# A change to a kernel

A Trainium2 kernel in Tile for eight cores. Each change is traced through the code before it is run; then its result is given, and at the end why.

## The inputs

From the reference program:

~~~python
kernel_name = 'mk_adj_ffn_d1_adj_r2_c25afa'
~~~

The reference program's inputs, by name, type and shape, before any split over the cores:

~~~text
x: bfloat16 [16, 512, 128]
adj: bfloat16 [512, 512]
L0_gnn_alpha_train: bfloat16 [512]
L0_gnn_w: bfloat16 [128, 128]
L0_gnn_d: bfloat16 [128]
L0_gnn_fc_in_w: bfloat16 [128, 128]
L0_gnn_fc_in_b: bfloat16 [128]
L0_ffn_router_w: bfloat16 [8, 128]
L0_ffn_w1: bfloat16 [8, 128, 128]
L0_ffn_b1: bfloat16 [8, 128]
L0_ffn_w2: bfloat16 [8, 128, 128]
L0_ffn_b2: bfloat16 [8, 128]
~~~

## The kernel

This version passes the check below.

~~~python
from math import comb
import concourse.bass as bass
import concourse.tile as tile
from concourse import mybir
BF = mybir.dt.bfloat16
F32 = mybir.dt.float32
ACT = mybir.ActivationFunctionType
OP = mybir.AluOpType
AX = mybir.AxisListType
ET = mybir.EngineType
NB = 2
NT = 4
D = 128
N = 512
E = 8
STEPS = 8
DT = 1.0 / STEPS
S = 1.0 - DT
KAP = 0.25
def input_shard_spec():
    return {"x": (("core_a", "core_b", "hbm"), None, None)}
def kernel(tc, ins, outs):
    nc = tc.nc
    with (
        tc.sbuf_pool(name="sb", bufs=1) as sb,
        tc.sbuf_pool(name="hp", bufs=6) as hp,
        tc.psum_pool(name="ps", bufs=8) as ps,
    ):
        with tc.manual_schedule(engines={ET.PE, ET.DVE, ET.Activation, ET.Pool, ET.SP}):
            body(tc, nc, ins, outs[0], sb, hp, ps)
def body(tc, nc, ins, out, sb, hp, ps):
    V, A, P, PE, SY = nc.vector, nc.scalar, nc.gpsimd, nc.tensor, nc.sync
    groups = [list(range(8))]
    def bank(shape, dt, name):
        return ps.tile(shape, dt, name=name, tag="bank")
    def T(shape, dt, name):
        return sb.tile(shape, dt, name=name)
    warm = T([128, 512], BF, "warm")
    V.memset(warm[:], 0.0)
    ident = T([128, 128], BF, "ident")
    P.memset(ident[:], 0.0)
    P.affine_select(out=ident[:], in_=ident[:], compare_op=OP.not_equal, fill=1.0, base=0,
                    pattern=[[-1, 128]], channel_multiplier=1)
    mhalf = T([128, NT], F32, "mhalf")
    P.memset(mhalf[:], -0.5)
    gw = T([128, 1], F32, "gw")
    A.activation(gw[:], warm[:, 0:1], ACT.Gelu)
    xs = [T([128, NT, D], BF, f"xs{b}") for b in range(NB)]
    adjn = [T([128, 2, N], BF, f"adjn{h}") for h in range(2)]
    alpha_r = T([128, N], BF, "alpha_r")
    alpha_c = T([128, NT], BF, "alpha_c")
    wn = T([128, D], BF, "wn")
    Fn = T([128, D], BF, "Fn")
    dcol = T([128, 1], BF, "dcol")
    bcol = T([128, 1], BF, "bcol")
    rw = T([E, D], BF, "rw")
    b1n = T([E, D], BF, "b1n")
    b2n = T([E, D], BF, "b2n")
    w1 = T([128, E, D], BF, "w1")
    w2 = T([128, E, D], BF, "w2")
    adjv = ins["adj"][:, :].rearrange("(p t) m -> p t m", t=NT)
    al = ins["L0_gnn_alpha_train"]
    SY.dma_start(out=wn[:], in_=ins["L0_gnn_w"][:, :])
    SY.dma_start(out=xs[0][:], in_=ins["x"][0].rearrange("(p t) d -> p t d", t=NT))
    SY.dma_start(out=dcol[:], in_=ins["L0_gnn_d"][:].rearrange("(p o) -> p o", o=1))
    SY.dma_start(out=adjn[0][:], in_=adjv[:, 0:2])
    SY.dma_start(out=alpha_r[:], in_=al[:].unsqueeze(0).to_broadcast([128, N]))
    SY.dma_start(out=adjn[1][:], in_=adjv[:, 2:4])
    SY.dma_start(out=Fn[:], in_=ins["L0_gnn_fc_in_w"][:, :])
    SY.dma_start(out=bcol[:], in_=ins["L0_gnn_fc_in_b"][:].rearrange("(p o) -> p o", o=1))
    SY.dma_start(out=alpha_c[:], in_=al[:].rearrange("(p t) -> p t", t=NT))
    SY.dma_start(out=xs[1][:], in_=ins["x"][1].rearrange("(p t) d -> p t d", t=NT))
    SY.dma_start(out=rw[:], in_=ins["L0_ffn_router_w"][:, :])
    SY.dma_start(out=b1n[:], in_=ins["L0_ffn_b1"][:, :])
    SY.dma_start(out=b2n[:], in_=ins["L0_ffn_b2"][:, :])
    SY.dma_start(out=w1[:], in_=ins["L0_ffn_w1"][:, :, :].rearrange("e d f -> d e f"))
    SY.dma_start(out=w2[:], in_=ins["L0_ffn_w2"][:, :, :].rearrange("e d f -> d e f"))
    vpid = nc.vector.partition_id()
    pwm = bank([128, 512], F32, "warmps")
    for i in range(6):
        PE.matmul(pwm[:], lhsT=warm[:, 0:128], rhs=warm[:], start=True, stop=True)
    sc = {}
    for nm, c in (("2s", 2 * S), ("s", S), ("s2", S * S), ("2s2", 2 * S * S), ("s4", S ** 4)):
        sc[nm] = T([128, 128], BF, "sc" + nm)
        V.tensor_scalar(sc[nm][:], ident[:], c, None, OP.mult)
    sP = T([128, 4, 128], BF, "sP")
    for i in range(4):
        V.tensor_scalar(sP[:, i], ident[:], S ** (i + 1), None, OP.mult)
    sI = T([128, 8, 128], F32, "sI")
    for i in range(8):
        V.tensor_scalar(sI[:, i], ident[:], S ** (i + 1), None, OP.mult)
    def ln_stats(src, nm):
        st = T([128, NT, 6], F32, nm + "st")
        mv = T([128, NT, 2], F32, nm + "mv")
        for t in range(NT):
            V.bn_stats(st[:, t], src[:, t])
        for t in range(NT):
            V.bn_aggr(mv[:, t], st[:, t])
        ve = T([128, NT], F32, nm + "ve")
        V.tensor_scalar(ve[:], mv[:, :, 1], 1e-5, None, OP.add)
        rs = T([128, NT], F32, nm + "rs")
        P.tensor_tensor(rs[:], ve[:], mhalf[:], OP.pow)
        return mv, rs
    def ln_apply(src, dst, mv, rs, add, nm):
        sh = T([128, NT], F32, nm + "sh")
        V.scalar_tensor_tensor(sh[:], mv[:, :, 0], -1.0, rs[:], OP.mult, OP.mult)
        if add:
            V.tensor_scalar(sh[:], sh[:], add, None, OP.add)
        for t in range(NT):
            if t % 2:
                A.activation(dst[:, t], src[:, t], ACT.Identity, scale=rs[:, t:t + 1], bias=sh[:, t:t + 1])
            else:
                V.tensor_scalar(dst[:, t], src[:, t], rs[:, t:t + 1], sh[:, t:t + 1], OP.mult, OP.add)
    x0 = [T([128, NT, D], BF, f"x0{b}") for b in range(NB)]
    KT = [[T([128, NT, 128], BF, f"KT{j}{b}") for b in range(NB)] for j in range(3)]
    K1 = [T([128, NT, D], BF, f"K1{b}") for b in range(NB)]
    mv0, rs0 = ln_stats(xs[0], "a0")
    def tposes(src, nm):
        pt = bank([128, NT, 128], BF, nm)
        for t in range(NT):
            PE.transpose(pt[:, t], src[:, t], ident[:])
        return pt
    dc = T([128, 1], F32, "dc")
    V.tensor_scalar(dc[:], dcol[:], 0.0, 1.0, OP.max, OP.min)
    pw = bank([128, 128], BF, "pw")
    PE.transpose(pw[:], wn[:], ident[:])
    wT = T([128, 128], BF, "wT")
    A.mul(wT[:], pw[:], DT)
    dwT = T([128, 128], BF, "dwT")
    V.tensor_scalar(dwT[:], pw[:], dc[:], None, OP.mult)
    Rb = T([128, 4, 128], BF, "Rb")
    Vb = T([128, 8, 128], BF, "Vb")
    p1 = bank([128, 4, 128], F32, "p1")
    PE.matmul(p1[:, 0], lhsT=wT[:], rhs=dwT[:], start=True, stop=True)
    A.copy(Rb[:, 0], p1[:, 0])
    V.tensor_tensor(Vb[:, 0], p1[:, 0], sI[:, 0], OP.add)
    a_t = T([128, NT, 128], BF, "a_t")
    A.activation(a_t[:].rearrange("p t q -> p q t"), alpha_r[:].rearrange("p (q t) -> p q t", t=NT),
                 ACT.Tanh, scale=0.5)
    a_r = T([128, NT, 128], BF, "a_r")
    V.tensor_scalar(a_r[:], a_t[:], DT / 4, DT / 4, OP.mult, OP.add)
    PE.matmul(p1[:, 1], lhsT=Rb[:, 0], rhs=Rb[:, 0], start=True, stop=False)
    PE.matmul(p1[:, 1], lhsT=sc["2s"][:], rhs=Rb[:, 0], start=False, stop=True)
    A.copy(Rb[:, 1], p1[:, 1])
    def Mn(nt, mt):
        return adjn[nt // 2][:, nt % 2].rearrange("p (q t) -> p t q", t=NT)[:, mt]
    Bt = T([128, NT, NT, 128], BF, "Bt")
    def bt_build(nt):
        pt = bank([128, NT, 128], BF, "btp")
        for mt in range(NT):
            PE.transpose(pt[:, mt], Mn(nt, mt), ident[:])
        V.tensor_tensor(Bt[:, :, nt], pt[:], a_r[:, nt:nt + 1].to_broadcast([128, NT, 128]), OP.mult)
    for nt in range(2):
        V.tensor_tensor(Mn(nt, nt), Mn(nt, nt), ident[:], OP.subtract)
    for nt in range(2):
        bt_build(nt)
    PE.matmul(p1[:, 2], lhsT=Rb[:, 0], rhs=Rb[:, 1], start=True, stop=False)
    PE.matmul(p1[:, 2], lhsT=sc["s"][:], rhs=Rb[:, 1], start=False, stop=False)
    PE.matmul(p1[:, 2], lhsT=sc["s2"][:], rhs=Rb[:, 0], start=False, stop=True)
    PE.matmul(p1[:, 3], lhsT=Rb[:, 1], rhs=Rb[:, 1], start=True, stop=False)
    PE.matmul(p1[:, 3], lhsT=sc["2s2"][:], rhs=Rb[:, 1], start=False, stop=True)
    A.copy(Rb[:, 2:4], p1[:, 2:4])
    ln_apply(xs[0], x0[0], mv0, rs0, KAP, "a0")
    V.tensor_tensor(Vb[:, 1:4], p1[:, 1:4], sI[:, 1:4], OP.add)
    for nt in range(2, 4):
        V.tensor_tensor(Mn(nt, nt), Mn(nt, nt), ident[:], OP.subtract)
    for nt in range(2, 4):
        bt_build(nt)
    p5 = bank([128, 4, 128], F32, "p5")
    PE.matmul(p5[:], lhsT=Rb[:, 3], rhs=Rb[:], start=True, stop=False)
    PE.matmul(p5[:], lhsT=sc["s4"][:], rhs=Rb[:], start=False, stop=False)
    PE.matmul(p5[:], lhsT=Rb[:, 3], rhs=sP[:], start=False, stop=True)
    pk0 = tposes(x0[0], "k0t0")
    A.copy(KT[0][0][:], pk0[:])
    def k1_mm(b):
        pk = bank([128, NT, D], F32, f"pk{b}")
        for nt in range(NT):
            for mt in range(NT):
                PE.matmul(pk[:, nt], lhsT=Bt[:, mt, nt], rhs=x0[b][:, mt], start=mt == 0, stop=mt == NT - 1)
        A.copy(K1[b][:], pk[:])
    def k1t(b):
        pt = tposes(K1[b], f"k1t{b}")
        V.tensor_copy(KT[1][b][:], pt[:])
    def k2_mm(b):
        pk = bank([128, N], F32, f"pkk{b}")
        for mt in range(NT):
            PE.matmul(pk[:], lhsT=K1[b][:, mt], rhs=Bt[:, mt].rearrange("p n q -> p (n q)"),
                      start=mt == 0, stop=mt == NT - 1)
        A.copy(KT[2][b][:].rearrange("p n q -> p (n q)"), pk[:])
    a_c = T([128, NT], F32, "a_c")
    A.activation(a_c[:], alpha_c[:], ACT.Tanh, scale=0.5)
    V.tensor_scalar(a_c[:], a_c[:], DT / 4, DT / 4, OP.mult, OP.add)
    acb = a_c[:].unsqueeze(2).to_broadcast([128, NT, 64])
    Xa = T([128, NT, 64], BF, "Xa")
    Xb = T([128, NT, 64], BF, "Xb")
    Xc = T([128, NT, 64], BF, "Xc")
    V.tensor_tensor(Xa[:], Bt[:].rearrange("p t n q -> p t (n q)")[:, :, bass.ds(vpid * 64, 64)], acb, OP.mult)
    def lmulBt(X, nm):
        pt = bank([128, NT, 64], F32, nm)
        for mt in range(NT):
            for it in range(NT):
                PE.matmul(pt[:, mt], lhsT=Mn(it, mt), rhs=X[:, it], start=it == 0, stop=it == NT - 1)
        return pt
    k1_mm(0)
    V.tensor_tensor(Vb[:, 4:8], p5[:], sI[:, 4:8], OP.add)
    p_ = lmulBt(Xa, "xb")
    V.tensor_tensor(Xb[:], p_[:], acb, OP.mult)
    fst = T([128, 6], F32, "fst")
    fmv = T([128, 2], F32, "fmv")
    V.bn_stats(fst[:], Fn[:])
    V.bn_aggr(fmv[:], fst[:])
    fb = T([128, 1], F32, "fb")
    V.scalar_tensor_tensor(fb[:], bcol[:], 1.0 / (D * KAP), fmv[:, 0:1], OP.mult, OP.subtract)
    Fs = {}
    for c in sorted({comb(8, k) for k in range(9)}):
        Fs[c] = T([128, 128], BF, f"Fs{c}")
        V.tensor_scalar(Fs[c][:], Fn[:], fb[:], float(c) / DT, OP.add, OP.mult)
    cI = {}
    for c in sorted({comb(k + m, k) for k in range(8) for m in range(8 - k)}):
        cI[c] = T([128, 128], BF, f"cI{c}")
        V.tensor_scalar(cI[c][:], ident[:], float(c), -float(c) / D, OP.mult, OP.add)
    G = T([128, 9, 128], BF, "G")
    def Vp(n):
        return ident[:] if n == 0 else Vb[:, n - 1]
    def gmm(pt, k):
        for m in range(8 - k):
            PE.matmul(pt, lhsT=cI[comb(k + m, k)][:], rhs=Vp(m), start=m == 0, stop=False)
        PE.matmul(pt, lhsT=Fs[comb(8, k)][:], rhs=Vp(8 - k), start=k == 8, stop=True)
    k1t(0)
    k2_mm(0)
    p_ = lmulBt(Xb, "xc")
    A.copy(Xc[:], p_[:])
    mv1, rs1 = ln_stats(xs[1], "a1")
    ln_apply(xs[1], x0[1], mv1, rs1, KAP, "a1")
    C3 = T([128, NT, 8, 64], BF, "C3")
    with tc.collective(replica_groups=groups, shared_outs=[C3[:]], sems=1) as cc:
        (r0,) = cc.sems
        inc = cc.remote_dma_broadcast_einops(C3[:].rearrange("p t r c -> p t (r c)"), Xc[:],
                                             remote_sem=r0, repeat="R p t c -> S p t (R c)")
        cc.wait_inc(r0, inc, acquire=[C3[:]])
    g8 = bank([128, 128], F32, "g8")
    gmm(g8[:], 8)
    A.mul(G[:, 8], g8[:], DT)
    gh = bank([128, 4, 128], F32, "gh1")
    for k in (7, 6, 5, 4):
        gmm(gh[:, k - 4], k)
    A.mul(G[:, 4:8], gh[:], DT)
    pk1 = tposes(x0[1], "k0t1")
    A.copy(KT[0][1][:], pk1[:])
    k1_mm(1)
    gl = bank([128, 4, 128], F32, "gh0")
    for k in (3, 2, 1, 0):
        gmm(gl[:, k], k)
    A.mul(G[:, 0:4], gl[:], DT)
    def tgroup(i, b, last):
        pt = bank([128, NT, D], F32, f"T{i}{b}")
        for nt in range(NT):
            for j in range(3):
                PE.matmul(pt[:, nt], lhsT=KT[j][b][:, nt], rhs=G[:, 3 * i + j], start=(nt == 0 and j == 0),
                          stop=(last and nt == NT - 1 and j == 2))
        return pt
    def horner(pt, z):
        for nt in range(NT):
            for mt in range(NT):
                PE.matmul(pt[:, nt], lhsT=C3[:, mt, 2 * nt:2 * nt + 2].rearrange("p r c -> p (r c)"),
                          rhs=z[:, mt], start=False, stop=(nt == NT - 1 and mt == NT - 1))
    x1 = [T([128, NT, D], F32, f"x1{b}") for b in range(NB)]
    xn = [T([128, NT, D], BF, f"xn{b}") for b in range(NB)]
    res = [T([128, NT, D], F32, f"res{b}") for b in range(NB)]
    xT = [T([128, NT, 128], BF, f"xT{b}") for b in range(NB)]
    z2 = [T([128, NT, D], BF, f"z2{b}") for b in range(NB)]
    z1 = [T([128, NT, D], BF, f"z1{b}") for b in range(NB)]
    rwT = T([128, E], BF, "rwT")
    b1T = T([128, E], F32, "b1T")
    tb = T([128, NT, E], F32, "tb")
    b2p = T([128, D], BF, "b2p")
    cw = [T([128, NT, 128], BF, f"cw{b}") for b in range(NB)]
    def router_consts():
        V.memset(b2p[:], 0.0)
        for b in range(NB):
            V.memset(cw[b][:], 0.0)
        for e in range(E):
            V.memset(tb[:, :, e], -1e-6 * e)
        V.tensor_copy(b2p[0:E], b2n[:])
    def router_tr():
        pr = bank([128, 2, E], BF, "pr")
        PE.transpose(pr[:, 0], rw[:], ident[0:E, 0:E])
        PE.transpose(pr[:, 1], b1n[:], ident[0:E, 0:E])
        A.copy(rwT[:], pr[:, 0])
        A.copy(b1T[:], pr[:, 1])
    router_consts()
    k1t(1)
    t20 = tgroup(2, 0, True)
    A.copy(z2[0][:], t20[:])
    k2_mm(1)
    t10 = tgroup(1, 0, False)
    t21 = tgroup(2, 1, True)
    A.copy(z2[1][:], t21[:])
    router_tr()
    horner(t10, z2[0])
    V.tensor_copy(z1[0][:], t10[:])
    t11 = tgroup(1, 1, False)
    t00 = tgroup(0, 0, False)
    horner(t00, z1[0])
    def x1_ln(b, t0):
        V.tensor_tensor(x1[b][:], t0[:], xs[b][:], OP.add)
        mv, rs = ln_stats(x1[b], f"b{b}")
        ln_apply(x1[b], xn[b], mv, rs, 0.0, f"b{b}")
        P.tensor_tensor(res[b][:], x1[b][:], xn[b][:], OP.add)
    def xt_mm(b):
        pt = tposes(xn[b], f"xt{b}")
        A.copy(xT[b][:], pt[:])
    horner(t11, z2[1])
    A.copy(z1[1][:], t11[:])
    x1_ln(0, t00)
    t01 = tgroup(0, 1, False)
    horner(t01, z1[1])
    cT = [T([128, NT, 128], BF, f"cT{b}") for b in range(NB)]
    cB = [T([128, E, N], BF, f"cB{b}") for b in range(NB)]
    def router_mm(b):
        pl = bank([128, NT, E], F32, f"pl{b}")
        for t in range(NT):
            PE.matmul(pl[:, t], lhsT=xT[b][:, t], rhs=rwT[:], start=True, stop=True)
        return pl
    def router_dve(b, pl):
        sh = [128, NT, E]
        lg, mx, mk, dl, th, om, ex, em = (T(sh, F32, f"r{n}{b}") for n in range(8))
        V.tensor_tensor(lg[:], pl[:], tb[:], OP.add)
        for t in range(NT):
            V.max(mx[:, t], lg[:, t])
        V.tensor_tensor(dl[:], lg[:], mx[:, :, 0:1].to_broadcast(sh), OP.subtract)
        A.activation(th[:], dl[:], ACT.Tanh, scale=0.5)
        V.tensor_tensor(mk[:], lg[:], mx[:, :, 1:2].to_broadcast(sh), OP.is_ge)
        V.tensor_scalar(om[:], th[:], -1.0, 1.0, OP.mult, OP.add)
        V.reciprocal(om[:], om[:])
        V.scalar_tensor_tensor(ex[:], th[:], 1.0, om[:], OP.add, OP.mult)
        V.tensor_tensor(em[:], ex[:], mk[:], OP.mult)
        s2 = T([128, NT], F32, f"s2{b}")
        sz = T([128, NT], F32, f"sz{b}")
        V.tensor_reduce(s2[:], em[:], AX.X, OP.add)
        V.tensor_reduce(sz[:], ex[:], AX.X, OP.add)
        V.scalar_tensor_tensor(s2[:], sz[:], 1e-12, s2[:], OP.mult, OP.max)
        V.reciprocal(s2[:], s2[:])
        V.tensor_tensor(cw[b][:, :, 0:E], em[:], s2[:].unsqueeze(2).to_broadcast(sh), OP.mult)
    def router_ct(b):
        pc = tposes(cw[b], f"pc{b}")
        V.tensor_copy(cT[b][:], pc[:])
        for e in range(E):
            SY.dma_start(out=cB[b][:, e],
                         in_=cT[b][e:e + 1].rearrange("p t q -> p (t q)").unsqueeze(1).to_broadcast([1, 128, N]))
    o = [T([128, NT, D], BF, f"o{b}") for b in range(NB)]
    hgs = {}
    def h_mm(b, e):
        ph = bank([128, N], F32, f"ph{b}")
        PE.matmul(ph[:], lhsT=w1[:, e], rhs=xT[b][:].rearrange("p t q -> p (t q)"), start=True, stop=True)
        hg = hp.tile([128, N], BF, name="hg", bufs=8)
        A.activation(hg[:], ph[:], ACT.Gelu, bias=b1T[:, e:e + 1])
        hgs[b, e] = hg
    def y_b2(b):
        py = bank([128, NT, D], F32, f"py{b}")
        for t in range(NT):
            PE.matmul(py[:, t], lhsT=cT[b][:, t], rhs=b2p[:], start=t == 0, stop=False)
        return py
    def hs_mul(b, e):
        hs = hp.tile([128, N], BF, name="hs", bufs=4)
        V.tensor_tensor(hs[:], hgs.pop((b, e))[:], cB[b][:, e], OP.mult)
        return hs
    def y_mm(b, e, py):
        hs = hs_mul(b, e)
        for t in range(NT):
            PE.matmul(py[:, t], lhsT=hs[:, 128 * t:128 * t + 128], rhs=w2[:, e], start=False,
                      stop=(e == E - 1 and t == NT - 1))
    ev = [T([128, 8, NT * D], BF, f"ev{b}") for b in range(NB)]
    ov = out.rearrange("(r b) (p t) d -> b p r (t d)", b=NB, t=NT)
    def send(b):
        with tc.collective(replica_groups=groups, shared_outs=[ev[b][:]], sems=1) as cc:
            inc = cc.remote_dma_broadcast_einops(ev[b][:], o[b][:].rearrange("p t d -> p (t d)"),
                                                 remote_sem=cc.sems[0], repeat="R p f -> S p R f")
            cc.wait_inc(cc.sems[0], inc, acquire=[ev[b][:]])
        SY.dma_start(out=ov[b], in_=ev[b][:])
    xt_mm(0)
    pl0 = router_mm(0)
    router_dve(0, pl0)
    for e in range(4):
        h_mm(0, e)
    x1_ln(1, t01)
    router_ct(0)
    for e in range(4, 6):
        h_mm(0, e)
    py0 = y_b2(0)
    for e in range(8):
        if e + 6 < 8:
            h_mm(0, e + 6)
        if e == 2:
            xt_mm(1)
            pl1 = router_mm(1)
            router_dve(1, pl1)
        if e >= 3 and e - 3 < 4:
            h_mm(1, e - 3)
        y_mm(0, e, py0)
    router_ct(1)
    V.tensor_tensor(o[0][:], py0[:], res[0][:], OP.add)
    send(0)
    h_mm(1, 5)
    h_mm(1, 4)
    py1 = y_b2(1)
    for e in range(8):
        if e + 6 < 8:
            h_mm(1, e + 6)
        y_mm(1, e, py1)
    V.tensor_tensor(o[1][:], py1[:], res[1][:], OP.add)
    send(1)
~~~

## The check

Each version is built for the chip and then run in the instruction-level simulator with its race detector on. The run must end, and the outputs must be finite and agree with the reference within bounds. A version can fail by a data race, a semaphore race, a deadlock, NaN or inf, wrong values, a read of memory that it has not written, or a refusal by the build. The simulator fills memory that was never written with NaN and refuses most reads of bytes that still belong to an earlier tile. Tile gives a tile its slot at its first write; tiles of one tag take their slots in the order in which the code first writes them, while other ready work may be reordered; a deadlock over slots is found when the kernel is built.

## Change 1, to the kernel above

~~~diff
--- before.py
+++ after.py
@@ -31,8 +31,8 @@
 def body(tc, nc, ins, out, sb, hp, ps):
     V, A, P, PE, SY = nc.vector, nc.scalar, nc.gpsimd, nc.tensor, nc.sync
     groups = [list(range(8))]
-    def bank(shape, dt, name):
-        return ps.tile(shape, dt, name=name, tag="bank")
+    def bank(shape, dt, name, tag="bank"):
+        return ps.tile(shape, dt, name=name, tag=tag, bufs=3 if tag == "ph" else 5)
     def T(shape, dt, name):
         return sb.tile(shape, dt, name=name)
     warm = T([128, 512], BF, "warm")
@@ -47,7 +47,6 @@
     A.activation(gw[:], warm[:, 0:1], ACT.Gelu)
     xs = [T([128, NT, D], BF, f"xs{b}") for b in range(NB)]
     adjn = [T([128, 2, N], BF, f"adjn{h}") for h in range(2)]
-    alpha_r = T([128, N], BF, "alpha_r")
     alpha_c = T([128, NT], BF, "alpha_c")
     wn = T([128, D], BF, "wn")
     Fn = T([128, D], BF, "Fn")
@@ -64,11 +63,10 @@
     SY.dma_start(out=xs[0][:], in_=ins["x"][0].rearrange("(p t) d -> p t d", t=NT))
     SY.dma_start(out=dcol[:], in_=ins["L0_gnn_d"][:].rearrange("(p o) -> p o", o=1))
     SY.dma_start(out=adjn[0][:], in_=adjv[:, 0:2])
-    SY.dma_start(out=alpha_r[:], in_=al[:].unsqueeze(0).to_broadcast([128, N]))
+    SY.dma_start(out=alpha_c[:], in_=al[:].rearrange("(p t) -> p t", t=NT))
     SY.dma_start(out=adjn[1][:], in_=adjv[:, 2:4])
     SY.dma_start(out=Fn[:], in_=ins["L0_gnn_fc_in_w"][:, :])
     SY.dma_start(out=bcol[:], in_=ins["L0_gnn_fc_in_b"][:].rearrange("(p o) -> p o", o=1))
-    SY.dma_start(out=alpha_c[:], in_=al[:].rearrange("(p t) -> p t", t=NT))
     SY.dma_start(out=xs[1][:], in_=ins["x"][1].rearrange("(p t) d -> p t d", t=NT))
     SY.dma_start(out=rw[:], in_=ins["L0_ffn_router_w"][:, :])
     SY.dma_start(out=b1n[:], in_=ins["L0_ffn_b1"][:, :])
@@ -76,69 +74,80 @@
     SY.dma_start(out=w1[:], in_=ins["L0_ffn_w1"][:, :, :].rearrange("e d f -> d e f"))
     SY.dma_start(out=w2[:], in_=ins["L0_ffn_w2"][:, :, :].rearrange("e d f -> d e f"))
     vpid = nc.vector.partition_id()
-    pwm = bank([128, 512], F32, "warmps")
-    for i in range(6):
-        PE.matmul(pwm[:], lhsT=warm[:, 0:128], rhs=warm[:], start=True, stop=True)
+    pwm = bank([128, 512], F32, "warmps", "ph")
+    def spin(n, cols=128):
+        for i in range(n):
+            PE.matmul(pwm[:, 0:cols], lhsT=warm[:, 0:128], rhs=warm[:, 0:cols], start=True, stop=True)
+    spin(5, 512)
     sc = {}
-    for nm, c in (("2s", 2 * S), ("s", S), ("s2", S * S), ("2s2", 2 * S * S), ("s4", S ** 4)):
+    for nm, c in (("2s", 2 * S), ("s", S), ("s2", S * S), ("2s2", 2 * S * S), ("s4", S ** 4), ("n", -1.0)):
         sc[nm] = T([128, 128], BF, "sc" + nm)
         V.tensor_scalar(sc[nm][:], ident[:], c, None, OP.mult)
     sP = T([128, 4, 128], BF, "sP")
     for i in range(4):
         V.tensor_scalar(sP[:, i], ident[:], S ** (i + 1), None, OP.mult)
     sI = T([128, 8, 128], F32, "sI")
-    for i in range(8):
-        V.tensor_scalar(sI[:, i], ident[:], S ** (i + 1), None, OP.mult)
-    def ln_stats(src, nm):
-        st = T([128, NT, 6], F32, nm + "st")
-        mv = T([128, NT, 2], F32, nm + "mv")
-        for t in range(NT):
-            V.bn_stats(st[:, t], src[:, t])
-        for t in range(NT):
-            V.bn_aggr(mv[:, t], st[:, t])
-        ve = T([128, NT], F32, nm + "ve")
-        V.tensor_scalar(ve[:], mv[:, :, 1], 1e-5, None, OP.add)
-        rs = T([128, NT], F32, nm + "rs")
-        P.tensor_tensor(rs[:], ve[:], mhalf[:], OP.pow)
-        return mv, rs
-    def ln_apply(src, dst, mv, rs, add, nm):
-        sh = T([128, NT], F32, nm + "sh")
-        V.scalar_tensor_tensor(sh[:], mv[:, :, 0], -1.0, rs[:], OP.mult, OP.mult)
-        if add:
-            V.tensor_scalar(sh[:], sh[:], add, None, OP.add)
-        for t in range(NT):
-            if t % 2:
-                A.activation(dst[:, t], src[:, t], ACT.Identity, scale=rs[:, t:t + 1], bias=sh[:, t:t + 1])
-            else:
-                V.tensor_scalar(dst[:, t], src[:, t], rs[:, t:t + 1], sh[:, t:t + 1], OP.mult, OP.add)
+    cI = {}
+    for c in sorted({comb(k + m, k) for k in range(8) for m in range(8 - k)}):
+        cI[c] = T([128, 128], BF, f"cI{c}")
+        A.activation(cI[c][:], ident[:], ACT.Copy, scale=float(c), bias=-float(c) / D)
     x0 = [T([128, NT, D], BF, f"x0{b}") for b in range(NB)]
     KT = [[T([128, NT, 128], BF, f"KT{j}{b}") for b in range(NB)] for j in range(3)]
     K1 = [T([128, NT, D], BF, f"K1{b}") for b in range(NB)]
-    mv0, rs0 = ln_stats(xs[0], "a0")
-    def tposes(src, nm):
-        pt = bank([128, NT, 128], BF, nm)
+    lnb = {}
+    def ln_stats(b):
+        st = T([128, NT, 6], F32, f"ast{b}")
+        mv = T([128, NT, 2], F32, f"amv{b}")
+        for t in range(NT):
+            V.bn_stats(st[:, t], xs[b][:, t])
+        for t in range(NT):
+            V.bn_aggr(mv[:, t], st[:, t])
+        ve = T([128, NT], F32, f"ave{b}")
+        V.tensor_scalar(ve[:], mv[:, :, 1], 1e-5, None, OP.add)
+        rs = T([128, NT], F32, f"ars{b}")
+        P.tensor_tensor(rs[:], ve[:], mhalf[:], OP.pow)
+        lnb[b] = mv, rs
+    def ln_apply(b):
+        mv, rs = lnb[b]
+        sh = T([128, NT], F32, f"ash{b}")
+        V.scalar_tensor_tensor(sh[:], mv[:, :, 0], -1.0, rs[:], OP.mult, OP.mult)
+        V.tensor_scalar(sh[:], sh[:], KAP, None, OP.add)
+        for t in range(NT):
+            if t == 3:
+                A.activation(x0[b][:, t], xs[b][:, t], ACT.Identity, scale=rs[:, t:t + 1], bias=sh[:, t:t + 1])
+            else:
+                V.tensor_scalar(x0[b][:, t], xs[b][:, t], rs[:, t:t + 1], sh[:, t:t + 1], OP.mult, OP.add)
+    def tposes(src, nm, tag="bank"):
+        pt = bank([128, NT, 128], BF, nm, tag)
         for t in range(NT):
             PE.transpose(pt[:, t], src[:, t], ident[:])
         return pt
     dc = T([128, 1], F32, "dc")
     V.tensor_scalar(dc[:], dcol[:], 0.0, 1.0, OP.max, OP.min)
+    V.tensor_scalar(sI[:, 0], ident[:], S, None, OP.mult)
+    ln_stats(0)
     pw = bank([128, 128], BF, "pw")
     PE.transpose(pw[:], wn[:], ident[:])
+    spin(3, 256)
     wT = T([128, 128], BF, "wT")
     A.mul(wT[:], pw[:], DT)
     dwT = T([128, 128], BF, "dwT")
-    V.tensor_scalar(dwT[:], pw[:], dc[:], None, OP.mult)
+    A.activation(dwT[:], pw[:], ACT.Copy, scale=dc[:])
     Rb = T([128, 4, 128], BF, "Rb")
     Vb = T([128, 8, 128], BF, "Vb")
     p1 = bank([128, 4, 128], F32, "p1")
     PE.matmul(p1[:, 0], lhsT=wT[:], rhs=dwT[:], start=True, stop=True)
+    spin(2, 256)
     A.copy(Rb[:, 0], p1[:, 0])
     V.tensor_tensor(Vb[:, 0], p1[:, 0], sI[:, 0], OP.add)
-    a_t = T([128, NT, 128], BF, "a_t")
-    A.activation(a_t[:].rearrange("p t q -> p q t"), alpha_r[:].rearrange("p (q t) -> p q t", t=NT),
-                 ACT.Tanh, scale=0.5)
-    a_r = T([128, NT, 128], BF, "a_r")
-    V.tensor_scalar(a_r[:], a_t[:], DT / 4, DT / 4, OP.mult, OP.add)
+    a_c = T([128, NT], F32, "a_c")
+    A.activation(a_c[:], alpha_c[:], ACT.Tanh, scale=0.5)
+    V.tensor_scalar(a_c[:], a_c[:], DT / 4, DT / 4, OP.mult, OP.add)
+    da = T([128, NT, 128], BF, "da")
+    for t in range(NT):
+        V.tensor_scalar(da[:, t], ident[:], a_c[:, t:t + 1], None, OP.mult)
+    for i in range(1, 8):
+        V.tensor_scalar(sI[:, i], ident[:], S ** (i + 1), None, OP.mult)
     PE.matmul(p1[:, 1], lhsT=Rb[:, 0], rhs=Rb[:, 0], start=True, stop=False)
     PE.matmul(p1[:, 1], lhsT=sc["2s"][:], rhs=Rb[:, 0], start=False, stop=True)
     A.copy(Rb[:, 1], p1[:, 1])
@@ -146,32 +155,34 @@
         return adjn[nt // 2][:, nt % 2].rearrange("p (q t) -> p t q", t=NT)[:, mt]
     Bt = T([128, NT, NT, 128], BF, "Bt")
     def bt_build(nt):
-        pt = bank([128, NT, 128], BF, "btp")
+        pt = bank([128, NT, 128], F32, "btp")
         for mt in range(NT):
-            PE.transpose(pt[:, mt], Mn(nt, mt), ident[:])
-        V.tensor_tensor(Bt[:, :, nt], pt[:], a_r[:, nt:nt + 1].to_broadcast([128, NT, 128]), OP.mult)
-    for nt in range(2):
-        V.tensor_tensor(Mn(nt, nt), Mn(nt, nt), ident[:], OP.subtract)
-    for nt in range(2):
-        bt_build(nt)
+            PE.matmul(pt[:, mt], lhsT=Mn(nt, mt), rhs=da[:, nt], start=True, stop=mt != nt)
+            if mt == nt:
+                PE.matmul(pt[:, mt], lhsT=sc["n"][:], rhs=da[:, nt], start=False, stop=True)
+        if nt % 2:
+            V.tensor_copy(Bt[:, :, nt], pt[:])
+        else:
+            A.copy(Bt[:, :, nt], pt[:])
+    bt_build(0)
+    bt_build(1)
     PE.matmul(p1[:, 2], lhsT=Rb[:, 0], rhs=Rb[:, 1], start=True, stop=False)
     PE.matmul(p1[:, 2], lhsT=sc["s"][:], rhs=Rb[:, 1], start=False, stop=False)
     PE.matmul(p1[:, 2], lhsT=sc["s2"][:], rhs=Rb[:, 0], start=False, stop=True)
     PE.matmul(p1[:, 3], lhsT=Rb[:, 1], rhs=Rb[:, 1], start=True, stop=False)
     PE.matmul(p1[:, 3], lhsT=sc["2s2"][:], rhs=Rb[:, 1], start=False, stop=True)
     A.copy(Rb[:, 2:4], p1[:, 2:4])
-    ln_apply(xs[0], x0[0], mv0, rs0, KAP, "a0")
+    ln_apply(0)
+    bt_build(2)
+    bt_build(3)
     V.tensor_tensor(Vb[:, 1:4], p1[:, 1:4], sI[:, 1:4], OP.add)
-    for nt in range(2, 4):
-        V.tensor_tensor(Mn(nt, nt), Mn(nt, nt), ident[:], OP.subtract)
-    for nt in range(2, 4):
-        bt_build(nt)
     p5 = bank([128, 4, 128], F32, "p5")
     PE.matmul(p5[:], lhsT=Rb[:, 3], rhs=Rb[:], start=True, stop=False)
     PE.matmul(p5[:], lhsT=sc["s4"][:], rhs=Rb[:], start=False, stop=False)
     PE.matmul(p5[:], lhsT=Rb[:, 3], rhs=sP[:], start=False, stop=True)
-    pk0 = tposes(x0[0], "k0t0")
-    A.copy(KT[0][0][:], pk0[:])
+    def k0t(b):
+        pt = tposes(x0[b], f"k0t{b}", "ph")
+        A.copy(KT[0][b][:], pt[:])
     def k1_mm(b):
         pk = bank([128, NT, D], F32, f"pk{b}")
         for nt in range(NT):
@@ -179,7 +190,7 @@
                 PE.matmul(pk[:, nt], lhsT=Bt[:, mt, nt], rhs=x0[b][:, mt], start=mt == 0, stop=mt == NT - 1)
         A.copy(K1[b][:], pk[:])
     def k1t(b):
-        pt = tposes(K1[b], f"k1t{b}")
+        pt = tposes(K1[b], f"k1t{b}", "ph")
         V.tensor_copy(KT[1][b][:], pt[:])
     def k2_mm(b):
         pk = bank([128, N], F32, f"pkk{b}")
@@ -187,9 +198,6 @@
             PE.matmul(pk[:], lhsT=K1[b][:, mt], rhs=Bt[:, mt].rearrange("p n q -> p (n q)"),
                       start=mt == 0, stop=mt == NT - 1)
         A.copy(KT[2][b][:].rearrange("p n q -> p (n q)"), pk[:])
-    a_c = T([128, NT], F32, "a_c")
-    A.activation(a_c[:], alpha_c[:], ACT.Tanh, scale=0.5)
-    V.tensor_scalar(a_c[:], a_c[:], DT / 4, DT / 4, OP.mult, OP.add)
     acb = a_c[:].unsqueeze(2).to_broadcast([128, NT, 64])
     Xa = T([128, NT, 64], BF, "Xa")
     Xb = T([128, NT, 64], BF, "Xb")
@@ -199,10 +207,11 @@
         pt = bank([128, NT, 64], F32, nm)
         for mt in range(NT):
             for it in range(NT):
-                PE.matmul(pt[:, mt], lhsT=Mn(it, mt), rhs=X[:, it], start=it == 0, stop=it == NT - 1)
+                PE.matmul(pt[:, mt], lhsT=Mn(it, mt), rhs=X[:, it], start=it == 0, stop=False)
+            PE.matmul(pt[:, mt], lhsT=sc["n"][:], rhs=X[:, mt], start=False, stop=True)
         return pt
+    k0t(0)
     k1_mm(0)
-    V.tensor_tensor(Vb[:, 4:8], p5[:], sI[:, 4:8], OP.add)
     p_ = lmulBt(Xa, "xb")
     V.tensor_tensor(Xb[:], p_[:], acb, OP.mult)
     fst = T([128, 6], F32, "fst")
@@ -215,10 +224,7 @@
     for c in sorted({comb(8, k) for k in range(9)}):
         Fs[c] = T([128, 128], BF, f"Fs{c}")
         V.tensor_scalar(Fs[c][:], Fn[:], fb[:], float(c) / DT, OP.add, OP.mult)
-    cI = {}
-    for c in sorted({comb(k + m, k) for k in range(8) for m in range(8 - k)}):
-        cI[c] = T([128, 128], BF, f"cI{c}")
-        V.tensor_scalar(cI[c][:], ident[:], float(c), -float(c) / D, OP.mult, OP.add)
+    V.tensor_tensor(Vb[:, 4:8], p5[:], sI[:, 4:8], OP.add)
     G = T([128, 9, 128], BF, "G")
     def Vp(n):
         return ident[:] if n == 0 else Vb[:, n - 1]
@@ -229,29 +235,24 @@
     k1t(0)
     k2_mm(0)
     p_ = lmulBt(Xb, "xc")
-    A.copy(Xc[:], p_[:])
-    mv1, rs1 = ln_stats(xs[1], "a1")
-    ln_apply(xs[1], x0[1], mv1, rs1, KAP, "a1")
+    V.tensor_copy(Xc[:], p_[:])
+    ln_stats(1)
     C3 = T([128, NT, 8, 64], BF, "C3")
     with tc.collective(replica_groups=groups, shared_outs=[C3[:]], sems=1) as cc:
         (r0,) = cc.sems
         inc = cc.remote_dma_broadcast_einops(C3[:].rearrange("p t r c -> p t (r c)"), Xc[:],
                                              remote_sem=r0, repeat="R p t c -> S p t (R c)")
         cc.wait_inc(r0, inc, acquire=[C3[:]])
-    g8 = bank([128, 128], F32, "g8")
+    g8 = bank([128, 128], F32, "g8", "ph")
     gmm(g8[:], 8)
     A.mul(G[:, 8], g8[:], DT)
     gh = bank([128, 4, 128], F32, "gh1")
     for k in (7, 6, 5, 4):
         gmm(gh[:, k - 4], k)
     A.mul(G[:, 4:8], gh[:], DT)
-    pk1 = tposes(x0[1], "k0t1")
-    A.copy(KT[0][1][:], pk1[:])
+    ln_apply(1)
+    k0t(1)
     k1_mm(1)
-    gl = bank([128, 4, 128], F32, "gh0")
-    for k in (3, 2, 1, 0):
-        gmm(gl[:, k], k)
-    A.mul(G[:, 0:4], gl[:], DT)
     def tgroup(i, b, last):
         pt = bank([128, NT, D], F32, f"T{i}{b}")
         for nt in range(NT):
@@ -259,89 +260,100 @@
                 PE.matmul(pt[:, nt], lhsT=KT[j][b][:, nt], rhs=G[:, 3 * i + j], start=(nt == 0 and j == 0),
                           stop=(last and nt == NT - 1 and j == 2))
         return pt
+    def hmm(pt, z, nt, stop):
+        for mt in range(NT):
+            PE.matmul(pt[:, nt], lhsT=C3[:, mt, 2 * nt:2 * nt + 2].rearrange("p r c -> p (r c)"),
+                      rhs=z[:, mt], start=False, stop=stop and mt == NT - 1)
     def horner(pt, z):
         for nt in range(NT):
-            for mt in range(NT):
-                PE.matmul(pt[:, nt], lhsT=C3[:, mt, 2 * nt:2 * nt + 2].rearrange("p r c -> p (r c)"),
-                          rhs=z[:, mt], start=False, stop=(nt == NT - 1 and mt == NT - 1))
-    x1 = [T([128, NT, D], F32, f"x1{b}") for b in range(NB)]
+            hmm(pt, z, nt, nt == NT - 1)
     xn = [T([128, NT, D], BF, f"xn{b}") for b in range(NB)]
     res = [T([128, NT, D], F32, f"res{b}") for b in range(NB)]
     xT = [T([128, NT, 128], BF, f"xT{b}") for b in range(NB)]
     z2 = [T([128, NT, D], BF, f"z2{b}") for b in range(NB)]
     z1 = [T([128, NT, D], BF, f"z1{b}") for b in range(NB)]
+    t0s = {}
+    def final_mm(b, fill=()):
+        pt = bank([128, NT, D], F32, f"T0{b}")
+        t0s[b] = pt
+        fill = list(fill)
+        for nt in range(NT):
+            PE.matmul(pt[:, nt], lhsT=ident[:], rhs=xs[b][:, nt], start=True, stop=False)
+            for j in range(3):
+                PE.matmul(pt[:, nt], lhsT=KT[j][b][:, nt], rhs=G[:, j], start=False, stop=False)
+            hmm(pt, z1[b], nt, True)
+            if nt < len(fill):
+                fill[nt]()
+    def ln2(b):
+        pt = t0s[b]
+        st = T([128, NT, 6], F32, f"bst{b}")
+        mv = T([128, NT, 2], F32, f"bmv{b}")
+        rs = T([128, NT], F32, f"brs{b}")
+        ve = T([128, NT], F32, f"bve{b}")
+        def apply(t):
+            V.tensor_scalar(xn[b][:, t], pt[:, t], mv[:, t, 0:1], rs[:, t:t + 1], OP.subtract, OP.mult)
+        for t in range(NT):
+            V.bn_stats(st[:, t], pt[:, t])
+            V.bn_aggr(mv[:, t], st[:, t])
+            V.tensor_scalar(ve[:, t:t + 1], mv[:, t, 1:2], 1e-5, None, OP.add)
+            P.tensor_tensor(rs[:, t:t + 1], ve[:, t:t + 1], mhalf[:, t:t + 1], OP.pow)
+            if t:
+                apply(t - 1)
+        apply(NT - 1)
+    def res_add(b):
+        P.tensor_tensor(res[b][:], t0s[b][:], xn[b][:], OP.add)
+    def xt_mm(b):
+        pt = bank([128, NT, 128], BF, f"xt{b}")
+        for h in range(2):
+            for t in (2 * h, 2 * h + 1):
+                PE.transpose(pt[:, t], xn[b][:, t], ident[:])
+            A.copy(xT[b][:, 2 * h:2 * h + 2], pt[:, 2 * h:2 * h + 2])
     rwT = T([128, E], BF, "rwT")
     b1T = T([128, E], F32, "b1T")
-    tb = T([128, NT, E], F32, "tb")
+    tb = T([128, E], BF, "tb")
+    ones = T([128, 128], BF, "ones")
     b2p = T([128, D], BF, "b2p")
     cw = [T([128, NT, 128], BF, f"cw{b}") for b in range(NB)]
+    cT = [T([128, NT, 128], BF, f"cT{b}") for b in range(NB)]
+    cB = [T([128, E, N], BF, f"cB{b}") for b in range(NB)]
+    rinv = [T([128, NT], F32, f"rinv{b}") for b in range(NB)]
     def router_consts():
         V.memset(b2p[:], 0.0)
         for b in range(NB):
             V.memset(cw[b][:], 0.0)
-        for e in range(E):
-            V.memset(tb[:, :, e], -1e-6 * e)
+        V.memset(tb[:], 0.0)
+        V.memset(ones[:], 1.0)
+        for e in range(1, E):
+            V.memset(tb[0:1, e:e + 1], -1e-6 * e)
         V.tensor_copy(b2p[0:E], b2n[:])
     def router_tr():
-        pr = bank([128, 2, E], BF, "pr")
+        pr = bank([128, 2, E], BF, "pr", "ph")
         PE.transpose(pr[:, 0], rw[:], ident[0:E, 0:E])
         PE.transpose(pr[:, 1], b1n[:], ident[0:E, 0:E])
         A.copy(rwT[:], pr[:, 0])
         A.copy(b1T[:], pr[:, 1])
-    router_consts()
-    k1t(1)
-    t20 = tgroup(2, 0, True)
-    A.copy(z2[0][:], t20[:])
-    k2_mm(1)
-    t10 = tgroup(1, 0, False)
-    t21 = tgroup(2, 1, True)
-    A.copy(z2[1][:], t21[:])
-    router_tr()
-    horner(t10, z2[0])
-    V.tensor_copy(z1[0][:], t10[:])
-    t11 = tgroup(1, 1, False)
-    t00 = tgroup(0, 0, False)
-    horner(t00, z1[0])
-    def x1_ln(b, t0):
-        V.tensor_tensor(x1[b][:], t0[:], xs[b][:], OP.add)
-        mv, rs = ln_stats(x1[b], f"b{b}")
-        ln_apply(x1[b], xn[b], mv, rs, 0.0, f"b{b}")
-        P.tensor_tensor(res[b][:], x1[b][:], xn[b][:], OP.add)
-    def xt_mm(b):
-        pt = tposes(xn[b], f"xt{b}")
-        A.copy(xT[b][:], pt[:])
-    horner(t11, z2[1])
-    A.copy(z1[1][:], t11[:])
-    x1_ln(0, t00)
-    t01 = tgroup(0, 1, False)
-    horner(t01, z1[1])
-    cT = [T([128, NT, 128], BF, f"cT{b}") for b in range(NB)]
-    cB = [T([128, E, N], BF, f"cB{b}") for b in range(NB)]
     def router_mm(b):
         pl = bank([128, NT, E], F32, f"pl{b}")
         for t in range(NT):
-            PE.matmul(pl[:, t], lhsT=xT[b][:, t], rhs=rwT[:], start=True, stop=True)
+            PE.matmul(pl[:, t], lhsT=xT[b][:, t], rhs=rwT[:], start=True, stop=False)
+            PE.matmul(pl[:, t], lhsT=ones[:], rhs=tb[:], start=False, stop=True)
         return pl
     def router_dve(b, pl):
         sh = [128, NT, E]
-        lg, mx, mk, dl, th, om, ex, em = (T(sh, F32, f"r{n}{b}") for n in range(8))
-        V.tensor_tensor(lg[:], pl[:], tb[:], OP.add)
-        for t in range(NT):
-            V.max(mx[:, t], lg[:, t])
-        V.tensor_tensor(dl[:], lg[:], mx[:, :, 0:1].to_broadcast(sh), OP.subtract)
+        mx, mk, dl, th, em = (T(sh, F32, f"r{n}{b}") for n in range(5))
+        mid = T([128, NT], F32, f"rmid{b}")
+        s2 = T([128, NT], F32, f"rs2{b}")
+        for t in range(NT):
+            V.max(mx[:, t], pl[:, t])
+        V.tensor_tensor(mid[:], mx[:, :, 0], mx[:, :, 1], OP.add)
+        V.scalar_tensor_tensor(dl[:], pl[:], 2.0, mid[:].unsqueeze(2).to_broadcast(sh), OP.mult, OP.subtract)
         A.activation(th[:], dl[:], ACT.Tanh, scale=0.5)
-        V.tensor_tensor(mk[:], lg[:], mx[:, :, 1:2].to_broadcast(sh), OP.is_ge)
-        V.tensor_scalar(om[:], th[:], -1.0, 1.0, OP.mult, OP.add)
-        V.reciprocal(om[:], om[:])
-        V.scalar_tensor_tensor(ex[:], th[:], 1.0, om[:], OP.add, OP.mult)
-        V.tensor_tensor(em[:], ex[:], mk[:], OP.mult)
-        s2 = T([128, NT], F32, f"s2{b}")
-        sz = T([128, NT], F32, f"sz{b}")
+        V.tensor_tensor(mk[:], pl[:], mx[:, :, 1:2].to_broadcast(sh), OP.is_ge)
+        V.scalar_tensor_tensor(cw[b][:, :, 0:E], th[:], 1.0, mk[:], OP.add, OP.mult)
+        V.scalar_tensor_tensor(em[:], th[:], 1.0, mk[:], OP.add, OP.mult)
         V.tensor_reduce(s2[:], em[:], AX.X, OP.add)
-        V.tensor_reduce(sz[:], ex[:], AX.X, OP.add)
-        V.scalar_tensor_tensor(s2[:], sz[:], 1e-12, s2[:], OP.mult, OP.max)
-        V.reciprocal(s2[:], s2[:])
-        V.tensor_tensor(cw[b][:, :, 0:E], em[:], s2[:].unsqueeze(2).to_broadcast(sh), OP.mult)
+        V.tensor_scalar(s2[:], s2[:], 1e-12, None, OP.max)
+        V.reciprocal(rinv[b][:], s2[:])
     def router_ct(b):
         pc = tposes(cw[b], f"pc{b}")
         V.tensor_copy(cT[b][:], pc[:])
@@ -350,10 +362,11 @@
                          in_=cT[b][e:e + 1].rearrange("p t q -> p (t q)").unsqueeze(1).to_broadcast([1, 128, N]))
     o = [T([128, NT, D], BF, f"o{b}") for b in range(NB)]
     hgs = {}
+    hss = {}
     def h_mm(b, e):
-        ph = bank([128, N], F32, f"ph{b}")
+        ph = bank([128, N], F32, f"ph{b}", "ph")
         PE.matmul(ph[:], lhsT=w1[:, e], rhs=xT[b][:].rearrange("p t q -> p (t q)"), start=True, stop=True)
-        hg = hp.tile([128, N], BF, name="hg", bufs=8)
+        hg = hp.tile([128, N], BF, name="hg", bufs=12)
         A.activation(hg[:], ph[:], ACT.Gelu, bias=b1T[:, e:e + 1])
         hgs[b, e] = hg
     def y_b2(b):
@@ -362,14 +375,17 @@
             PE.matmul(py[:, t], lhsT=cT[b][:, t], rhs=b2p[:], start=t == 0, stop=False)
         return py
     def hs_mul(b, e):
-        hs = hp.tile([128, N], BF, name="hs", bufs=4)
+        hs = hp.tile([128, N], BF, name="hs", bufs=6)
         V.tensor_tensor(hs[:], hgs.pop((b, e))[:], cB[b][:, e], OP.mult)
-        return hs
+        hss[b, e] = hs
     def y_mm(b, e, py):
-        hs = hs_mul(b, e)
+        hs = hss.pop((b, e))
         for t in range(NT):
             PE.matmul(py[:, t], lhsT=hs[:, 128 * t:128 * t + 128], rhs=w2[:, e], start=False,
                       stop=(e == E - 1 and t == NT - 1))
+    def o_out(b, py):
+        for t in range(NT):
+            V.scalar_tensor_tensor(o[b][:, t], py[:, t], rinv[b][:, t:t + 1], res[b][:, t], OP.mult, OP.add)
     ev = [T([128, 8, NT * D], BF, f"ev{b}") for b in range(NB)]
     ov = out.rearrange("(r b) (p t) d -> b p r (t d)", b=NB, t=NT)
     def send(b):
@@ -378,35 +394,59 @@
                                                  remote_sem=cc.sems[0], repeat="R p f -> S p R f")
             cc.wait_inc(cc.sems[0], inc, acquire=[ev[b][:]])
         SY.dma_start(out=ov[b], in_=ev[b][:])
+    router_consts()
+    t20 = tgroup(2, 0, True)
+    V.tensor_copy(z2[0][:], t20[:])
+    gl = bank([128, 4, 128], F32, "gh0")
+    for k in (3, 2, 1, 0):
+        gmm(gl[:, k], k)
+    A.mul(G[:, 0:4], gl[:], DT)
+    k1t(1)
+    k2_mm(1)
+    t10 = tgroup(1, 0, False)
+    router_tr()
+    t21 = tgroup(2, 1, True)
+    A.copy(z2[1][:], t21[:])
+    horner(t10, z2[0])
+    V.tensor_copy(z1[0][:], t10[:])
+    t11 = tgroup(1, 1, False)
+    final_mm(0)
+    ln2(0)
+    res_add(0)
+    horner(t11, z2[1])
+    V.tensor_copy(z1[1][:], t11[:])
     xt_mm(0)
     pl0 = router_mm(0)
     router_dve(0, pl0)
-    for e in range(4):
+    for e in range(3):
         h_mm(0, e)
-    x1_ln(1, t01)
+    final_mm(1, [lambda e=e: h_mm(0, e) for e in (3, 4, 5)])
     router_ct(0)
-    for e in range(4, 6):
-        h_mm(0, e)
+    ln2(1)
+    res_add(1)
+    h_mm(0, 6)
+    h_mm(0, 7)
     py0 = y_b2(0)
-    for e in range(8):
-        if e + 6 < 8:
-            h_mm(0, e + 6)
-        if e == 2:
-            xt_mm(1)
-            pl1 = router_mm(1)
-            router_dve(1, pl1)
-        if e >= 3 and e - 3 < 4:
-            h_mm(1, e - 3)
+    for e in range(3):
+        hs_mul(0, e)
+    for e in range(2):
         y_mm(0, e, py0)
+    xt_mm(1)
+    pl1 = router_mm(1)
+    router_dve(1, pl1)
+    for e in range(3):
+        h_mm(1, e)
+    y_mm(0, 2, py0)
     router_ct(1)
-    V.tensor_tensor(o[0][:], py0[:], res[0][:], OP.add)
+    for e in range(3, 8):
+        hs_mul(0, e)
+        y_mm(0, e, py0)
+        h_mm(1, e)
+    o_out(0, py0)
     send(0)
-    h_mm(1, 5)
-    h_mm(1, 4)
     py1 = y_b2(1)
     for e in range(8):
-        if e + 6 < 8:
-            h_mm(1, e + 6)
+        hs_mul(1, e)
         y_mm(1, e, py1)
-    V.tensor_tensor(o[1][:], py1[:], res[1][:], OP.add)
+    o_out(1, py1)
     send(1)
~~~

### Trace

1. The diff in its order:
   - `bank` gains a tag and `bufs`: "ph" has 3, "bank" has 5.
   - `alpha_r`, `a_t` and `a_r` go; the `alpha_c` load moves up.
   - `spin` writes `pwm` in tag "ph"; `sc["n"]` is added; `cI` moves to ScalarE.
   - `ln_stats` and `ln_apply` become per-batch for x0 only; `dwT` moves to ScalarE.
   - `a_c` moves up and `da` is added; `bt_build` uses matmuls into an F32 tile, and `adjn` is no longer edited.
   - `lmulBt` adds a `sc["n"]` term; `Vb[:, 4:8]`, `ln_apply(1)` and the `gh0` group move.
   - `x1` goes; `final_mm`, `ln2`, `res_add` and a split `xt_mm` come in, around PSUM tile `t0s[b]`.
   - The router is rewritten: `tb` through a matmul, unnormalised `cw`, new `rinv`. `hg` has 12 slots and `hs` 6. `o_out` scales by `rinv`. The tail order changes.

2. PSUM space: 3 + 5 = 8 banks. The largest tiles, such as `[128, NT, D]` F32, take 4·128·4 = 2048 bytes, one bank. The skill's 8 banks of 2 KiB hold this exactly. The space closes.

3. Can the slots of "bank" block? First writes run pw, p1, btp ×4, p5, pk0, xb, pkk0, xc, gh1, pk1, T20, gh0, pkk1, T10, T21, T11, T00, xt0, pl0, T01, pc0, py0, xt1, pl1, pc1, py1.
   - First trip: pw and p1 with btp0 to btp2 fill five. btp3 takes the slot of pw, which `wT` and `dwT` have read. p5 takes one of the early btp slots, after its copy. p1 ends at the `Vb[:, 1:4]` add, which needs only p1 and `sI`.
   - Middle: at T11, T10 has its reader `z1[0]` ahead and T21 has `z2[1]` ahead. T00 needs only `z1[0]`, `G` and `xs`.
   - Last: py0 is live across xt1, pl1 and pc1, at most four with it. py1 follows readers that are all written earlier.
   No cycle appears.

4. Can "ph", `hg` or `hs` block? `pwm` has its last write in `spin(2, 256)`, before `k0t(0)`. Each later ph tile has a ScalarE or VectorE reader right after it. For `hg`, eight tiles of batch 0 plus `h_mm(1, 0..2)` make 11, below 12. `hs_mul(0, 0..2)` has by then been written and needs `cB[0]`, which comes from `router_ct(0)` above it. In the loop `hs_mul(0, 3)` pops before `h_mm(1, 3)`. For `hs`, at most three precede the `y_mm` calls, of six. These close.

5. Is the new Bt right? `lhsT=Mn(nt, mt), rhs=da[:, nt]` gives Mn.T times diag(a), so each column q is scaled by a of its node. The old code multiplied the transpose by `a_r` along that same axis. The diagonal case adds `sc["n"]`.T·da = −diag(a), matching the former subtraction of `ident`. `lmulBt` likewise adds −X[:, mt]. `da` is written from `a_c` before `bt_build(0)`, and `sc["n"]` before that. Closed.

6. Do the `start=True` flags in `final_mm` harm open groups? Each `nt` opens with the `ident` matmul, which clears the bits of the whole bank. The previous `nt` has already finished with `hmm(pt, z1[b], nt, True)`. The Trainium skill says that the bits are cleared and data kept, so the finished columns survive. The `fill` calls write ph banks. `tgroup` keeps one start per bank, and `horner` accumulates on set bits. Closed.

7. Router arithmetic: `dl` = 2l − (m1 + m2), so for the winner it is m1 − m2 and for the second it is m2 − m1. (1 + tanh(dl/2))·mk is twice the sigmoid, which is the top-two softmax up to a factor. The sum in `s2` divides it out through `rinv`, in `o_out`, where the `b2p` term is scaled too because `cT` carries the same weights. `tb` is zeroed and then row 0 is written, and `ones` picks that row once. `pl` is the only PSUM tensor input in each VectorE instruction. Closed.

8. New operands in `ln2`: `V.bn_stats(st[:, t], pt[:, t])` and `V.tensor_scalar(xn[b][:, t], pt[:, t], mv..., rs...)` read PSUM on VectorE with SBUF scalars, which is legal. The GpSimd instruction there, `P.tensor_tensor(rs[:, t:t + 1], ve[:, t:t + 1], mhalf[:, t:t + 1], OP.pow)`, has only SBUF tiles made by `T`, so it is legal. `o_out` reads `py` as its one PSUM input, with `rinv` and `res` in SBUF.

9. What memory does `res_add` read? The line is
   `P.tensor_tensor(res[b][:], t0s[b][:], xn[b][:], OP.add)`.
   `P` is `nc.gpsimd` from `V, A, P, PE, SY = nc.vector, nc.scalar, nc.gpsimd, ...`. `t0s[b]` is set in `final_mm` by `pt = bank([128, NT, D], F32, f"T0{b}")` and `t0s[b] = pt`. `bank` returns `ps.tile(...)`, and `ps` is `tc.psum_pool`. So input 0 is a PSUM tile on GpSimd.
   Was this so before? The removed line was `P.tensor_tensor(res[b][:], x1[b][:], xn[b][:], OP.add)`, with `x1` made by `T`, in SBUF; VectorE had evacuated `t0` into it. That copy went away when the residual was folded into PSUM by the `ident` matmul, but the engine of the add stayed.
   The Trainium skill's PSUM page says GpSimd has no PSUM port and that an op of that engine with a PSUM operand fails verification. `P` names the engine explicitly, so no engine choice can move the add to VectorE. `res_add(0)` and `res_add(1)` are both called unconditionally.

10. Remaining places: `send` is unchanged in form, with one semaphore per collective. `ln_apply(1)` now comes after the collective in text, but reads only `xs[1]` and its statistics. `G[:, 0:4]` is written before `t10` (j = 0 uses `G[:, 3]`) and before `final_mm`; `t20` reads only `G[:, 6:9]`, written by the g8 and gh1 copies. `z1[1]` is copied before `final_mm(1)`. No other fault is found.

11. Weighing: slots, values and accumulation all close. The one fault is `res_add`, whose GpSimd instruction takes a PSUM operand, independent of schedule. It is met when the instruction is built or verified, before any simulated run could show values. The forecast is a refusal by the build at the `res_add(0)` add.

Verdict before the run: the build refuses it (chance of passing: 3 in 100).

### Result

The version was refused by the build.

~~~text
ValueError: I-692 (InstTensorTensor): ins[0], tensor 'T00_635', is in PSUM, which the Pool engine (nc.gpsimd) cannot read or write, and the compiler refuses it. Issue this instruction on nc.vector or nc.scalar, or give it a tensor in SBUF
~~~

## Trying a fix

Step 9 found this fault. The refused InstTensorTensor I-692 is `res_add(0)`; its `ins[0]`, `T00_635`, is the PSUM tile that `final_mm(0)` stores in `t0s[0]`. VectorE can read it; `res_add(1)` shares the line, and no other GpSimd instruction has a PSUM operand.

~~~diff
--- before.py
+++ after.py
@@ -302,5 +302,5 @@
         apply(NT - 1)
     def res_add(b):
-        P.tensor_tensor(res[b][:], t0s[b][:], xn[b][:], OP.add)
+        V.tensor_tensor(res[b][:], t0s[b][:], xn[b][:], OP.add)
     def xt_mm(b):
         pt = bank([128, NT, 128], BF, f"xt{b}")
~~~

The add now has one PSUM input on VectorE, with `xn` and `res` in SBUF. It follows `ln2` on that engine, so `T00` and `T01` still end before any later tile needs their slots; at most four of the five bank tiles are live. No tile is added and the sum is the same. The remaining risk is a fault that the refusal hid, in the router or the slot order; passing is likely. Chance of passing: 88 in 100.

The patched version passed the check.

The run confirms that moving the one line in `res_add` cures the fault; the patched version was not run on a chip. It adds no order beyond VectorE's own queue, but gives up the add's place on GpSimd beside VectorE's work. Copying `t0s[b]` to SBUF on VectorE first would keep it there.

## Why change 1 failed

The deciding rule is in the message, and the Trainium skill's PSUM page agrees: GpSimd can neither read nor write PSUM. Before the change, `V.tensor_tensor(x1[b][:], t0[:], xs[b][:], OP.add)` brought the sum into SBUF, so the Pool add met only SBUF tiles. Folding `xs` into the PSUM group removed that tile but left the reader's engine as it was.

On a chip. The build refuses this version, so no program exists and nothing reaches a chip.

The trace in hindsight. The forecast was right, and for the right cause. Step 9 decided it by following `t0s[b]` back to `ps` and `P` back to `nc.gpsimd`.

Recounting the calls confirms step 3's list of first writes. Its "at most four with it" also stands in the order of the code: `res_add(1)`, the last reader of T01, is written before `y_b2(0)` makes py0. Its "T00 needs only `z1[0]`, `G` and `xs`" is too narrow: `final_mm(0)` also reads `ident`, `KT` and `C3`, all of which are written earlier in the code, so the closing stands.

The first result settles only the Pool operand. The patched version keeps the slots, flags and router arithmetic of steps 3 to 7 and passed, so those closings are supported there.

To carry over. When a change removes an SBUF copy of a matmul result and lets later instructions read the PSUM tile itself, check the engine of every one of those readers; one left on `nc.gpsimd` cannot take it.
